# A change to a kernel

A Trainium2 kernel in raw Bass. Each change is traced through the code before it is run; then its result is given, and at the end why.

## The inputs

From the reference program:

~~~python
kernel_name = 'mk_sandwich_d1_jaxref_r4_185ccd'
_drawn_inputs = setup_inputs
def setup_inputs(seed: int=0):
    np.random.seed(seed)
    _w = jnp.asarray
    def _L0_attn_setup():
        import jax, jax.numpy as jnp
        import numpy as np
        EMBED = 1024
        HEADS = 16
        HEAD_DIM = EMBED // HEADS
        ROT = 64
        B, S = (1, 512)
        MASK_VAL = -1000000000.0
        def _rotate_every_two(x):
            r = jnp.stack((x[..., 1::2], x[..., ::2]), axis=-1)
            return r.reshape(x.shape)
        def _fixed_pos_embedding(seq_len, rot_dim):
            inv_freq = 1.0 / 10000.0 ** (jnp.arange(0, rot_dim, 2, dtype=jnp.float32) / rot_dim)
            t = jnp.arange(seq_len, dtype=jnp.float32)
            sinusoid = jnp.einsum('i,j->ij', t, inv_freq)
            return (jnp.sin(sinusoid), jnp.cos(sinusoid))
        def _apply_rotary(x, sin, cos):
            sin = jnp.repeat(sin[None, :, None, :], 2, axis=3)
            cos = jnp.repeat(cos[None, :, None, :], 2, axis=3)
            return x * cos + _rotate_every_two(x) * sin
        key = jax.random.key(seed)
        ks = jax.random.split(key, 5)
        sc = 0.02
        return {'hidden_states': jax.random.normal(ks[0], (B, S, EMBED), jnp.float32), 'Wq': jax.random.normal(ks[1], (EMBED, EMBED), jnp.float32) * sc, 'Wk': jax.random.normal(ks[2], (EMBED, EMBED), jnp.float32) * sc, 'Wv': jax.random.normal(ks[3], (EMBED, EMBED), jnp.float32) * sc, 'Wo': jax.random.normal(ks[4], (EMBED, EMBED), jnp.float32) * sc}
    _L0_attn_in = _L0_attn_setup()
    def _L0_ffn_setup():
        import jax, jax.numpy as jnp
        import numpy as np
        ALPHA = 32
        R = 16
        SCALING = ALPHA / R
        key = jax.random.key(seed)
        k1, k2, k3, k4 = jax.random.split(key, 4)
        B_, S, D = (4, 512, 1024)
        H, r, O = (8, R, 1024)
        x = jax.random.normal(k1, (B_, S, D), dtype=jnp.float32)
        A = jax.random.normal(k2, (H, r, D), dtype=jnp.float32) * 0.02
        Bm = jax.random.normal(k3, (H, O, r), dtype=jnp.float32) * 0.02
        Wr = jax.random.normal(k4, (H, D), dtype=jnp.float32) * 0.02
        br = jnp.zeros((H,), dtype=jnp.float32)
        return {'x': x, 'A': A, 'B': Bm, 'Wr': Wr, 'br': br}
    _L0_ffn_in = _L0_ffn_setup()
    _d = {'L0_attn_hidden_states': _L0_attn_in['hidden_states'], 'L0_attn_Wq': _L0_attn_in['Wq'], 'L0_attn_Wk': _L0_attn_in['Wk'], 'L0_attn_Wv': _L0_attn_in['Wv'], 'L0_attn_Wo': _L0_attn_in['Wo'], 'L0_ffn_A': _L0_ffn_in['A'], 'L0_ffn_B': _L0_ffn_in['B'], 'L0_ffn_Wr': _L0_ffn_in['Wr'], 'L0_ffn_br': _L0_ffn_in['br']}
    _x0 = _d['L0_attn_hidden_states']
    _d['L0_attn_hidden_states'] = jax.random.normal(jax.random.fold_in(jax.random.key(seed), 1), (4, 512, 1024), dtype=_x0.dtype)
    del _x0
    return _d
def setup_inputs(seed=0):
    import zlib
    import numpy as np
    out = dict(_drawn_inputs(seed))
    spreads = {'L0_ffn_br': (0.0, 0.1)}
    factors = {}
    for name, (base, spread) in spreads.items():
        noise = np.random.default_rng([zlib.crc32(name.encode()), seed]).standard_normal(out[name].shape)
        drawn = base * np.exp(spread * noise) if base else spread * noise
        out[name] = jnp.asarray(drawn.astype(out[name].dtype))
    for name, factor in factors.items():
        out[name] = (out[name] * factor).astype(out[name].dtype)
    return out
~~~

## The kernel

This version passes the check below. Parts that the changes do not touch are left out, as marked.

~~~python
from contextlib import ExitStack
import concourse.bass as bass
from concourse import mybir
F32 = mybir.dt.float32
F32R = mybir.dt.float32r
ALU = mybir.AluOpType
ACT = mybir.ActivationFunctionType
AX = mybir.AxisListType
P = 128
EMBED = 1024
SEQ = 512
BATCHES = 4
# ... lines 13 to 15 left out
KC = EMBED // P
# ... lines 17 to 19 left out
HALVES = 2
UNITS = PAIRS * BATCHES
UPH = UNITS // HALVES
GROUP_MM = 3 * KC
MM_STEP = 3 * GROUP_MM // STEPS
TILES = TOKENS // P
EXPERTS = 8
# ... lines 27 to 33 stand in the diff
EPS = 1e-5
MASKED = -1e30
SOFT = 0.5 * DH ** -0.5
CHUNKS = 8
EARLY = TILES // 2
AHEAD = EARLY // 2
PART = KC // 2
def sandwich_kernel(nc, x, wqkv, wo, ar, bt, br, cos, sin, scratch, out):
    with ExitStack() as ctx:
        def sb(stack, name, shape, dt=F32):
            return stack.enter_context(nc.sbuf_tensor(name, shape, dt))
        def sem(name):
            return ctx.enter_context(nc.semaphore(name))
        bank = [ctx.enter_context(nc.psum_tensor(f"bank{i}", [P, 512], F32)) for i in range(8)]
# ... lines 48 to 50 left out
        o_ps = bank[6]
# ... lines 52 to 55 left out
        xT_hi = big_hi[:, :].rearrange("p (b c t) -> p b c t", b=2, c=KC)
        xT_lo = big_lo[:, :].rearrange("p (b c t) -> p b c t", b=2, c=KC)
        wo_hi = big_hi[:, :].rearrange("p (c n) -> p c n", c=KC)
        wo_lo = big_lo[:, :].rearrange("p (c n) -> p c n", c=KC)
# ... lines 60 to 62 left out
        oT_hi = w_hi[:, 0:2, :].rearrange("p i (c t) -> p i c t", c=KC)
        oT_lo = w_lo[:, 0:2, :].rearrange("p i (c t) -> p i c t", c=KC)
        xT_hold = [nc.dram_tensor(f"xT_hold_{n}", (P, KC, 2 * SEQ), F32, kind="Internal").ap() for n in ("hi", "lo")]
        xin = sb(ctx, "xin", [P, 2, EMBED])
        oT = xin[:, :, :].rearrange("p i (c t) -> p i c t", c=KC)
# ... lines 68 to 92 left out
        rsum = sb(sB, "rsum", [P, 4])
        rinv = sb(sB, "rinv", [P, 4])
        o_low = sb(sB, "o_low", [DH, SEQ])
        o_sum = sb(sB, "o_sum", [DH, 2, SEQ])
        xn = sb(sB, "xn", [P, 2, EMBED])
        hold_hi = xin[:, 1, :].rearrange("p (c t) -> p c t", c=KC)
        hold_lo = xn[:, 1, :].rearrange("p (c t) -> p c t", c=KC)
# ... lines 100 to 119 stand in the diff
        linv = sb(sC, "linv", [P, 1])
        score = sb(sC, "score", [P, LOGITS])
        wlow = sb(sC, "wlow", [P, HR])
        wlT_hi = sb(sC, "wlT_hi", [P, P], F32R)
        wlT_lo = sb(sC, "wlT_lo", [P, P], F32R)
        res = sb(sC, "res", [P, 2, EMBED])
        sC.close()
# ... lines 127 to 134 left out
        normed = sem("normed")
        tr_done = sem("tr_done")
        tr_hi = sem("tr_hi")
        tr_lo = sem("tr_lo")
        held = sem("held")
# ... lines 140 to 164 left out
        ffn_in = sem("ffn_in")
        ffn_hi_done = sem("ffn_hi_done")
        ffn_lo_done = sem("ffn_lo_done")
        oT_in = [sem(f"oT_in{i}") for i in range(2)]
        xres_in = [sem(f"xres_in{i}") for i in range(2)]
        oT_hi_done = sem("oT_hi_done")
        oT_lo_done = sem("oT_lo_done")
        y_done = sem("y_done")
        x1_done = sem("x1_done")
        x2t_done = sem("x2t_done")
        x2T_hi_done = sem("x2T_hi_done")
# ... lines 176 to 181 stand in the diff
        wlT_hi_done = sem("wlT_hi_done")
        wlT_lo_done = sem("wlT_lo_done")
        e_done = sem("e_done")
        res_done = sem("res_done")
        out_out = [sem(f"out_out{i}") for i in range(2)]
        gate_dve = sem("gate_dve")
        gate_pool = sem("gate_pool")
# ... lines 189 to 199 left out
        def v_fill(u, half, ahead):
            if ahead:
                return u - 1 + 2 * CHUNKS + 2 * (u - 2)
            return u - 1 + (2 * CHUNKS if half == 0 and isinstance(u, int) and u < 2 else 4 * CHUNKS)
# ... lines 204 to 209 left out
        def ahead_tile(u):
            return u + EARLY - 2
        def x_buffer(n):
            if not isinstance(n, int) or n >= EARLY:
                return xin[:, 0, :], x_in[0], 16 * (n - EARLY // 2)
            if n in (2, 3):
                return prob[:, 2 * n - 4:2 * n - 2, :].rearrange("p a b -> p (a b)"), x_in[n], 16
            return xin[:, n % 2, :], x_in[n % 2], 16 * (n // 2 + (1 if n < 2 else 0))
        def x_bank(batch, c):
            return bank[4 + c % 4] if batch == 0 else tr_ps
        def run_slots(eng, slot):
            for half in range(HALVES):
# ... lines 222 to 230 stand in the diff
                slot(PAIRS - 1, 0, half)
                slot(PAIRS - 1, 1, half)
            slot(PAIRS, 0, 1)
            slot(PAIRS, 1, 1)
        def tiled(t):
            return not isinstance(t, int) or 0 <= t < TILES
        def ln_first(t):
# ... lines 238 to 243 left out
        def _(sp):
            def load_x(n):
                if not isinstance(n, int) or n >= EARLY:
                    sp.wait_ge(normed, n)
                elif n >= 4:
                    sp.wait_ge(normed, n - 1 if n >= 6 else n - 3)
                dst, loaded, _ = x_buffer(n)
                sp.dma_start(dst, x[bass.ds(n * P, P), :]).then_inc(loaded, 16)
            def hold_x(n, fill):
                sp.wait_ge(tr_lo, fill + 3)
                for kept, staged in zip(xT_hold, (hold_hi, hold_lo)):
                    sp.dma_start(kept[:, :, bass.ds((n - EARLY) * P, P)], staged).then_inc(held, 16)
            def load_xT(b):
                sp.wait_ge(held, 32 * EARLY + 32)
# ... lines 258 to 262 left out
            def load_w(m, n, pair):
# ... lines 264 to 268 left out
                sp.dma_start(w_raw[:, m, :], wqkv[m, pair, :, :]).then_inc(w_in[m], 16)
            def store_o(u, pair, b, half, h):
                if real(u):
                    sp.wait_ge(osum_done, 2 * u + h + 1)
                    batch = 2 * half + b
                    sp.dma_start(scratch[2 * pair + h, :, batch * SEQ:(batch + 1) * SEQ],
# ... lines 275 to 298 left out
            load_x(0)
            load_x(1)
            load_w(0, 0, 0)
            load_x(2)
            load_x(3)
# ... lines 304 to 307 left out
            for n in range(4, 6):
                load_x(n)
            def slot(pair, b, half, ahead=False):
                u = 2 * pair + b + UPH * half
                crossing = isinstance(pair, int) and pair == 0
                stored = (PAIRS - 1, half - 1) if crossing else (pair - 1, half)
                more = b == 0 and not (isinstance(u, int) and u >= UNITS - 2)
                n = pair + PAIRS * half + 1
# ... lines 316 to 323 stand in the diff
                if isinstance(u, int) and u == UNITS - 1:
                    for c in range(5):
                        load_wo(c)
                    sp.wait_ge(normed, TILES)
                    for h in range(2):
                        sp.wait_ge(o_out[h], 16 * UPH)
                    load_oT(0, 0)
                    load_oT(1, 1)
                if isinstance(u, int) and u == UNITS + 1:
                    load_oT(2, 0)
                    load_oT(3, 1)
                if isinstance(u, int) and u == 0:
                    load_x(6)
                store_o(u - 2, stored[0], b, stored[1], 0)
                if isinstance(u, int) and u == 0:
# ... lines 339 to 344 stand in the diff
                store_o(u - 2, stored[0], b, stored[1], 1)
                if ahead:
                    hold_x(ahead_tile(u), v_fill(u, half, ahead))
            run_slots(sp, slot)
            sp.wait_ge(pv_done, HEADS * BATCHES)
            for h in range(2):
                sp.wait_ge(o_out[h], 16 * UNITS)
# ... lines 352 to 358 stand in the diff
                if more and late(t, 2):
                    load_oT(t + 2, i)
                if tiled(t - 2):
                    sp.wait_ge(res_done, t - 1)
                    sp.dma_start(out[bass.ds((t - 2) * P, P), :], res[:, i, :]).then_inc(out_out[i], 16)
                if more:
# ... lines 365 to 367 left out
            with sp.Fori(2, TILES - 4, 2) as t:
# ... lines 369 to 375 left out
        def _(pool):
# ... lines 377 to 392 left out
            def w_pairs(m, n):
# ... lines 394 to 399 left out
                pool.tensor_tensor(w_sum[:, 0:EMBED:2], even, odd, ALU.add)
                pool.tensor_tensor(w_sum[:, 1:EMBED:2], even, odd, ALU.subtract).then_inc(w_sum_done[m], 1)
            def w_low(m, n):
                pool.wait_ge(w_hi_done[m], n + 1)
                src = w_sum[:, :] if m < 2 else w_raw[:, m, :]
                pool.tensor_tensor(w_lo[:, m, :], src, w_hi[:, m, :].bitcast(F32), ALU.subtract
# ... lines 406 to 410 left out
            def slot(pair, b, half, ahead=False):
                u = 2 * pair + b + UPH * half
                n = pair + PAIRS * half
                for s in range(STEPS):
                    divide(u, s)
                    if s == 1 and b == 0 and real(u) and late(n, 1):
                        w_low(2, n)
                    if b == 1 and not (isinstance(u, int) and u >= UNITS - 1):
                        if s in (2, 5):
                            w_pairs(s // 5, n + 1)
                        if s in (4, 7):
                            w_low(s // 7, n + 1)
                    if isinstance(u, int) and u == UNITS - 1 and s in (4, 7):
                        oT_low(s // 7, s // 7)
                    if isinstance(u, int) and u == UNITS and s % 2:
                        pool.wait_ge(wo_hi_done, s + 1)
                        pool.tensor_tensor(wo_lo[:, s, :], wo_raw[s % 5], wo_hi[:, s, :].bitcast(F32), ALU.subtract
                                           ).then_inc(wo_lo_done[1], 1)
            def oT_low(t, i):
                pool.wait_ge(oT_hi_done, t + 1)
                pool.tensor_tensor(oT_lo[:, i, :, :], oT[:, i, :, :], oT_hi[:, i, :, :].bitcast(F32), ALU.subtract
                                   ).then_inc(oT_lo_done, 1)
            run_slots(pool, slot)
            def turn(t, i):
                if tiled(t - 2):
                    pool.wait_ge(normed, ln_third(t - 2) + 1)
                    pool.tensor_tensor(res[:, i, :], res[:, i, :], x1[:, i, :], ALU.add).then_inc(res_done, 1)
# ... lines 438 to 443 left out
            with pool.Fori(4, TILES - 2, 2) as t:
# ... lines 445 to 449 left out
        def _(act):
            def ln_start(n):
                act.wait_ge(ln_dve, LN_STEPS * n + 1)
                act.activation(lnv[:, :], ve[:, :], ACT.Ln).then_inc(ln_act, 1)
                act.wait_ge(ln_act, 2 * n + 1)
                act.activation(r0[:, :], lnv[:, :], ACT.Exp, scale=-0.5).then_inc(ln_act, 1)
            def ln_rstd(n):
                ln_start(n)
                act.wait_ge(ln_dve, LN_STEPS * n + LN_STEPS)
            def normal(dst, src):
                return act.activation(dst, src, ACT.Identity, bias=nmr[:, 0:1], scale=rstd[:, 0:1])
            def x_normal(n):
                act.wait_ge(ln_dve, LN_STEPS * (n + 1))
                if isinstance(n, int) and n >= 2:
                    act.wait_ge(tr_done, x_fill((n - 2) // 4, 2 * ((n - 2) % 4) + 1) + 1)
                normal(xn[:, n % 2 if isinstance(n, int) else 0, :], x_buffer(n)[0]).then_inc(normed, 1)
            def x_chunk(batch, c):
                act.wait_ge(tr_done, x_fill(batch, c) + 1)
                dst = xT_hi[:, batch % 2, 4 * (c % 2):4 * (c % 2) + 4, P * (c // 2):P * (c // 2) + P]
                act.activation(dst, x_bank(batch, c)[:, :].rearrange("p (c t) -> p c t", c=4), ACT.Copy).then_inc(tr_hi, 1)
            def hold_chunk(u, c, fill):
                act.wait_ge(tr_done, fill + c + 2)
                if c == 0:
                    act.wait_ge(held, 32 * (u - 1))
                act.activation(hold_hi[:, PART * c:PART * c + PART, :].bitcast(F32R),
                               tr_ps[:, :].rearrange("p (c t) -> p c t", c=PART), ACT.Copy).then_inc(tr_hi, 1)
            def w_high(m, n):
# ... lines 477 to 482 left out
                act.activation(w_hi[:, m, :], w_sum[:, :] if m < 2 else w_raw[:, m, :], ACT.Copy).then_inc(w_hi_done[m], 1)
            def exponent(u, s):
                a, q, g = trailing(u, s, 1)
                if real(a):
                    n = P * (q % QT + 1)
                    act.wait_ge(neg_done, g + 1)
                    act.activation(prob[:, q % 4, 0:n], prob[:, q % 4, 0:n], ACT.Exp, scale=-1.0,
                                   bias=nmax[:, q % 4:q % 4 + 1], accum_out=rsum[:, q % 4:q % 4 + 1]
                                   ).then_inc(exp_done, 1)
            def pt_high(u, s):
                a, q, g = trailing(u, s, 3)
                if real(a):
# ... lines 495 to 498 left out
                    act.activation(pT_hi[:, h, 0:i + 1, P * i:P * i + P],
                                   pt_ps[q % 2][:, 0:P * (i + 1)].rearrange("p (j t) -> p j t", j=i + 1),
                                   ACT.Copy).then_inc(pt_hi_done, 1)
            def q_high(u, b):
# ... lines 503 to 505 left out
                for h in range(2):
                    own = slice(DH * h, DH * h + DH)
                    act.activation(q_hl[own, b, h, :], rot[own, :], ACT.Copy).then_inc(qk_hi_done, 1)
            def k_high(u, b, h):
                own = slice(DH * h, DH * h + DH)
                act.wait_ge(rot_done, 2 * u + 2)
                act.activation(k_hh[own, b, h, :], rot[own, :], ACT.Copy).then_inc(qk_hi_done, 1)
            def v_raw(u, b):
                act.wait_ge(grp_done, 3 * u + 3)
                act.activation(raw[:, :], grp_ps[b][:, :], ACT.Copy).then_inc(v_read, 1)
            def v_high(u, b, fill):
# ... lines 517 to 519 left out
                act.activation(v_hl[:, b, :, :, 0:DH].rearrange("p j h d -> p (j h) d"),
                               tr_ps[:, :].rearrange("p (j d) -> p j d", d=DH), ACT.Copy).then_inc(tr_hi, 1)
            def o_lower(a, h):
# ... lines 523 to 526 left out
                act.activation(o_low[:, :], o_ps[DH:2 * DH, :], ACT.Copy).then_inc(olow_done, 1)
            def slot(pair, b, half, ahead=False):
                u = 2 * pair + b + UPH * half
                n = pair + PAIRS * half
                fill = v_fill(u, half, ahead)
                for s in range(STEPS):
                    tiles, chunks = x_turns(u, s)
                    exponent(u, s)
                    if s == 0 and real(u - 1):
                        v_raw(u - 1, 1 - b)
                    if s == 1 and real(u - 2):
                        o_lower(u - 2, 0)
                    if s == 5 and real(u - 2):
                        o_lower(u - 2, 1)
                    if s == 2 and real(u - 1):
# ... lines 542 to 548 stand in the diff
                        if s == 0 and b == 0 and late(n, 1):
                            w_high(2, n)
                        if s == 3:
                            q_high(u, b)
                        if s == 6:
                            k_high(u, b, 0)
                            k_high(u, b, 1)
                        if b == 1 and not (isinstance(u, int) and u == UNITS - 1):
                            if s == 3:
                                w_high(0, n + 1)
                            if s == 6:
                                w_high(1, n + 1)
                    for c in chunks:
# ... lines 562 to 568 stand in the diff
                    if isinstance(u, int) and u == UNITS - 1 and s in (3, 6):
                        act.wait_ge(grp_done, 3 * u + s // 3)
                        oT_high(s // 6, s // 6, 16)
                    if isinstance(u, int) and u == UNITS:
                        if s == 0:
                            act.wait_ge(grp_done, 3 * UNITS)
                        wo_high(s)
                    if isinstance(u, int) and u == UNITS + 1 and s == 5:
                        ln_start(ln_first(0))
            def wo_high(c):
                act.wait_ge(wo_in[c % 5], 16 * (c // 5 + 1))
                act.activation(wo_hi[:, c, :], wo_raw[c % 5], ACT.Copy).then_inc(wo_hi_done, 1)
            def oT_high(t, i, count):
# ... lines 582 to 584 left out
                act.activation(oT_hi[:, i, :, :], oT[:, i, :, :], ACT.Copy).then_inc(oT_hi_done, 1)
# ... lines 586 to 594 left out
            run_slots(act, slot)
            def x2T_high(t, k):
# ... lines 597 to 599 left out
                act.activation(x2T_hi[:, 4 * k:4 * k + 4, :], tr_ps[:, :].rearrange("p (c t) -> p c t", c=4),
                               ACT.Copy).then_inc(x2T_hi_done, 1)
            def turn(t, i):
# ... lines 603 to 607 left out
                if tiled(t - 2):
                    act.wait_ge(ln_dve, LN_STEPS * (ln_third(t - 2) + 1))
                    if late(t, 4):
                        act.wait_ge(out_out[i], 8 * (t - i) - 16)
                    for k in range(2):
                        done = normal(res[:, i, 512 * k:512 * k + 512], pt_ps[k][:, :])
                    done.then_inc(normed, 1)
                if middle:
                    x2T_high(t - 1, 1)
# ... lines 617 to 624 stand in the diff
                    if isinstance(t, int) and t == 0:
                        act.wait_ge(pv_done, HEADS * BATCHES)
                        act.wait_ge(osum_done, HEADS * BATCHES)
                    for k in range(2):
                        done = normal(z[:, 512 * k:512 * k + 512], y_ps[i][k][:, :])
                    done.then_inc(normed, 1)
                if tiled(t + 2) and not (isinstance(t, int) and t >= TILES - 2):
                    oT_high(t + 2, i, 8 * (t + 2 - i) + 16)
                if middle:
                    act.wait_ge(wlt_done, t)
                    if late(t, 2):
                        act.wait_ge(e_done, t - 1)
                    act.activation(wlT_hi[:, :], o_ps[:, WLT:WLT + P], ACT.Copy).then_inc(wlT_hi_done, 1)
                if tiled(t):
                    ln_rstd(ln_second(t))
# ... lines 640 to 646 stand in the diff
            turn(2, 0)
            turn(3, 1)
            with act.Fori(4, TILES - 2, 2) as t:
                turn(t, 0)
                turn(t + 1, 1)
            for t in range(TILES - 2, TILES + 2):
                turn(t, t % 2)
        @block.vector
        def _(dve):
# ... lines 656 to 662 left out
            def ln_variance(n):
# ... lines 664 to 667 left out
                dve.tensor_scalar(ve[:, :], mv[:, 1:2], EPS, None, ALU.add).then_inc(ln_dve, 1)
            def ln_scale(n):
# ... lines 670 to 674 left out
                dve.tensor_scalar(cc[:, :], rr[:, :], -0.5, 1.5, ALU.mult, ALU.add).then_inc(ln_dve, 1)
                if late(n, 1):
                    dve.wait_ge(normed, n)
# ... lines 678 to 682 left out
            def x_stats(n):
                tile, loaded, count = x_buffer(n)
                dve.wait_ge(loaded, count)
                ln_stats([tile[:, 0:512], tile[:, 512:1024]])
            def x_variance(n):
                x_stats(n)
                ln_variance(n)
            def x_chunk(batch, c):
# ... lines 691 to 693 left out
                dve.tensor_tensor(xT_lo[at], x_bank(batch, c)[:, :].rearrange("p (c t) -> p c t", c=4),
                                  xT_hi[at].bitcast(F32), ALU.subtract).then_inc(tr_lo, 1)
            def hold_chunk(u, c, fill):
# ... lines 697 to 700 left out
                dve.tensor_tensor(hold_lo[at].bitcast(F32R), tr_ps[:, :].rearrange("p (c t) -> p c t", c=PART),
                                  hold_hi[at], ALU.subtract).then_inc(tr_lo, 1)
            def negate(u, s):
                a, q, g = trailing(u, s, 1)
                if real(a):
# ... lines 706 to 710 left out
                    dve.tensor_tensor_reduce(prob[:, q % 4, 0:n], sc_ps[q % 2][:, 0:n], mask[:, SEQ - n:SEQ],
                                             -SOFT, 3e38, ALU.add, ALU.min, nmax[:, q % 4:q % 4 + 1]
# ... lines 713 to 720 left out
            def pt_low(u, s):
                a, q, g = trailing(u, s, 3)
                if real(a):
# ... lines 724 to 726 left out
                    dve.tensor_tensor(pT_lo[at], pt_ps[q % 2][:, 0:P * (i + 1)].rearrange("p (j t) -> p j t", j=i + 1),
                                      pT_hi[at].bitcast(F32), ALU.subtract).then_inc(pt_lo_done, 1)
# ... lines 729 to 735 left out
            def q_low(u, b, h):
                own, other = slice(DH * h, DH * h + DH), slice(DH * (1 - h), DH * (1 - h) + DH)
                dve.wait_ge(qk_hi_done, 4 * u + 1 + h)
                dve.tensor_tensor(q_hl[other, b, h, :], rot[own, :], q_hl[own, b, h, :].bitcast(F32),
                                  ALU.subtract).then_inc(qk_lo_done, 1)
            def k_low(u, b, h):
                own, other = slice(DH * h, DH * h + DH), slice(DH * (1 - h), DH * (1 - h) + DH)
                dve.wait_ge(qk_hi_done, 4 * u + 3 + h)
                dve.tensor_tensor(k_lo[own, b, h, :], rot[own, :], k_hh[own, b, h, :].bitcast(F32), ALU.subtract)
                dve.tensor_copy(k_hh[other, b, h, :], k_hh[own, b, h, :]).then_inc(qk_lo_done, 1)
            def v_low(b, fill):
                dve.wait_ge(tr_hi, fill + 1)
                dve.tensor_tensor(v_hl[:, b, :, :, DH:2 * DH].rearrange("p j h d -> p (j h) d"),
                                  tr_ps[:, :].rearrange("p (j d) -> p j d", d=DH),
                                  v_hl[:, b, :, :, 0:DH].rearrange("p j h d -> p (j h) d").bitcast(F32),
                                  ALU.subtract).then_inc(tr_lo, 1)
            def o_add(a, h):
# ... lines 753 to 755 left out
                dve.tensor_tensor(o_sum[:, h, :], o_ps[0:DH, :], o_low[:, :], ALU.add).then_inc(osum_done, 1)
            def slot(pair, b, half, ahead=False):
                u = 2 * pair + b + UPH * half
                fill = v_fill(u, half, ahead)
                for s in range(STEPS):
                    tiles, chunks = x_turns(u, s)
                    negate(u, s)
                    if real(u):
                        if s in (3, 6):
                            rotate(u, b, s // 6)
                    if s == 1 and real(u - 2):
                        o_add(u - 2, 0)
                    if s == 6 and real(u - 2):
                        o_add(u - 2, 1)
                    invert(u, s)
                    if s == 2 and real(u - 1):
                        v_low(1 - b, fill)
                    pt_low(u, s)
                    if s == 0 and real(u - 1):
                        k_low(u - 1, 1 - b, 1)
                    if real(u):
                        if s in (4, 5):
                            q_low(u, b, s - 4)
                        if s == 7:
                            k_low(u, b, 0)
                    for t in x_ready(u, s):
                        ln_scale(t)
                    for t in tiles:
# ... lines 784 to 792 stand in the diff
                    if isinstance(u, int) and u == UNITS and s % 2 == 0:
                        dve.wait_ge(wo_hi_done, s + 1)
                        dve.tensor_tensor(wo_lo[:, s, :], wo_raw[s % 5], wo_hi[:, s, :].bitcast(F32), ALU.subtract
                                          ).then_inc(wo_lo_done[0], 1)
                    if isinstance(u, int) and u == UNITS + 1 and s == 5:
                        y_variance(0, 0)
            def y_variance(t, i):
# ... lines 800 to 805 left out
            dve.tensor_reduce(sign[:, :], ident[:, 1:P:2], AX.X, ALU.add).then_inc(rope_set, 1)
            dve.wait_ge(rope_set, 1)
            dve.tensor_scalar(sign[:, :], sign[:, :], -2.0, 1.0, ALU.mult, ALU.add).then_inc(rope_set, 1)
            x_variance(0)
            x_stats(1)
            for n in range(6):
# ... lines 812 to 820 left out
                if n == 1:
                    dve.wait_ge(tables_in, 32)
                    dve.wait_ge(rope_set, 2)
                    dve.scalar_tensor_tensor(out=rope[:, :], in0=raw[:, :], scalar=sign[:, 0:1], in1=rope[:, :],
                                             op0=ALU.mult, op1=ALU.add).then_inc(rope_set, 1)
            run_slots(dve, slot)
            def turn(t, i):
# ... lines 828 to 831 left out
                if middle:
                    for k in range(2):
                        dve.wait_ge(x2T_hi_done, 2 * (t - 1) + k + 1)
                        dve.tensor_tensor(x2T_lo[:, 4 * k:4 * k + 4, :],
                                          tr_ps[:, :].rearrange("p (c t) -> p c t", c=4),
                                          x2T_hi[:, 4 * k:4 * k + 4, :].bitcast(F32), ALU.subtract
                                          ).then_inc(x2T_lo_done, 1)
                if tiled(t) and late(t, 1):
                    y_variance(t, i)
# ... lines 841 to 862 stand in the diff
                    dve.wait_ge(normed, ln_first(t) + 1)
                    dve.wait_ge(xres_in[i], 8 * (t - i) + 16)
                    if late(t, 2):
                        dve.wait_ge(res_done, t - 1)
                    if isinstance(t, int) and t == 0:
# ... lines 868 to 873 stand in the diff
                    dve.tensor_tensor(wlT_lo[:, :], o_ps[:, WLT:WLT + P], wlT_hi[:, :].bitcast(F32), ALU.subtract
                                      ).then_inc(wlT_lo_done, 1)
                if tiled(t):
                    dve.wait_ge(x1_done, t + 1)
# ... lines 878 to 884 stand in the diff
            turn(0, 0)
            turn(1, 1)
            turn(2, 0)
            turn(3, 1)
            with dve.Fori(4, TILES - 2, 2) as t:
                turn(t, 0)
# ... lines 891 to 894 left out
        def _(pe):
            def products(dst, terms, first, last):
                for n, (lhsT, rhs) in enumerate(terms):
                    mm = pe.matmul(dst, lhsT, rhs, start=first and n == 0, stop=last and n == len(terms) - 1)
                return mm
            def x_chunk(batch, c):
                f = x_fill(batch, c)
                pe.wait_ge(normed, 4 * batch + c // 2 + 1)
# ... lines 903 to 906 left out
                for k in range(4):
                    col = P * (4 * (c % 2) + k)
                    last = pe.transpose(x_bank(batch, c)[:, P * k:P * k + P], xn[:, c // 2 % 2, col:col + P], ident[:, :])
                last.then_inc(tr_done, 1)
            def hold_chunk(u, c, fill):
                pe.wait_ge(normed, ahead_tile(u) + 1)
                pe.wait_ge(tr_hi, fill + c + 1)
                pe.wait_ge(tr_lo, fill + c + 1)
                for k in range(PART):
                    col = P * (PART * c + k)
                    last = pe.transpose(tr_ps[:, P * k:P * k + P], xn[:, 0, col:col + P], ident[:, :])
                last.then_inc(tr_done, 1)
            def v_turn(u, fill):
# ... lines 920 to 922 left out
                for k in range(QT):
                    last = pe.transpose(tr_ps[:, P * k:P * k + P], raw[:, P * k:P * k + P], ident[:, :])
                last.then_inc(tr_done, 1)
            def project(u, b, n, half, first, count):
# ... lines 927 to 946 left out
            def scores(u, s, b):
                a, q, g = trailing(u, s, 1)
                if real(a):
# ... lines 950 to 957 left out
                    products(sc_ps[q % 2][:, kc], [(q_hl[:, ab, h, qc], k_hh[:, ab, h, kc]),
                                                   (q_hl[:, ab, h, qc], k_lo[:, ab, h, kc])], True, True
                             ).then_inc(s_done, 1)
            def turn_probs(u, s):
                a, q, g = trailing(u, s, 3)
                if real(a):
# ... lines 964 to 967 left out
                    for j in range(q % QT + 1):
                        last = pe.transpose(pt_ps[q % 2][:, P * j:P * j + P], prob[:, q % 4, P * j:P * j + P],
                                            ident[:, :])
                    last.then_inc(t_done, 1)
            def attend(a, b, h, fill):
                if real(a):
# ... lines 974 to 981 left out
                    for j in range(QT):
                        cols = slice(P * j, SEQ)
                        v = v_hl[:, b, j, h, :]
                        last = products(o_ps[:, cols], [(v, pT_hi[:, h, j, cols]), (v, pT_lo[:, h, j, cols])],
                                        j == 0, j == QT - 1)
                    last.then_inc(pv_done, 1)
            def y_half(t, i, k, c0, c1):
                if k == 0 and c0 == 0:
# ... lines 990 to 994 left out
                    if late(t, 2):
                        pe.wait_ge(normed, ln_first(t - 2) + 1)
                for c in range(c0, c1):
# ... lines 998 to 1001 left out
                    last = products(y_ps[i][k][:, :], [(oT_hi[:, i, c, :], wo_hi[:, c, cols]),
                                                       (oT_lo[:, i, c, :], wo_hi[:, c, cols]),
                                                       (oT_hi[:, i, c, :], wo_lo[:, c, cols])], c == 0, c == KC - 1)
                if k == 1 and c1 == KC:
                    last.then_inc(y_done, 1)
            def slot(pair, b, half, ahead=False):
                u = 2 * pair + b + UPH * half
                n = pair + PAIRS * half
                fill = v_fill(u, half, ahead)
                for s in range(STEPS):
                    third = MM_STEP // 3
                    def project_third(k):
                        if real(u):
                            project(u, b, n, half, MM_STEP * s + third * k, third)
                    project_third(0)
                    if s == 2 and real(u - 1):
                        v_turn(u - 1, fill)
                    scores(u, s, b)
                    project_third(1)
                    turn_probs(u, s)
                    project_third(2)
                    if s == 0:
                        attend(u - 2, b, 0, fill)
                    if s == 4:
                        attend(u - 2, b, 1, None)
                    _, chunks = x_turns(u, s)
                    for c in chunks:
                        x_chunk(1, c)
                    if ahead and s in (5, 6):
                        hold_chunk(u, s - 5, fill)
                    if isinstance(u, int) and STEPS * u + s in range(STEPS * UNITS + 2, STEPS * UNITS + KC + 2):
                        c = STEPS * (u - UNITS) + s - 2
                        y_half(0, 0, 0, c, c + 1)
                        y_half(0, 0, 1, c, c + 1)
# ... lines 1036 to 1039 left out
            run_slots(pe, slot)
            pe.wait_ge(neg_done, STEPS * UNITS)
            pe.wait_ge(osum_done, HEADS * BATCHES)
            def x2_turn(t, k):
                if k == 0:
                    pe.wait_ge(normed, ln_second(t) + 1)
# ... lines 1046 to 1048 left out
                for c in range(4):
                    last = pe.transpose(tr_ps[:, P * c:P * c + P], xn2[:, P * (4 * k + c):P * (4 * k + c) + P],
                                        ident[:, :])
                last.then_inc(x2t_done, 1)
            def low_rank(t):
                if isinstance(t, int) and t == 0:
                    pe.wait_ge(ffn_lo_done, 2)
                if late(t, 1):
                    pe.wait_ge(wlT_hi_done, t)
                    pe.wait_ge(wlT_lo_done, t)
                for c in range(KC):
# ... lines 1060 to 1067 stand in the diff
                pe.wait_ge(wlT_lo_done, t + 1)
                if late(t, 1):
                    pe.wait_ge(normed, ln_third(t - 1) + 1)
                for k in range(2):
                    cols = slice(512 * k, 512 * k + 512)
                    last = products(pt_ps[k][:, :], [(wlT_hi[:, :], bt_hi[:, cols]), (wlT_lo[:, :], bt_hi[:, cols]),
                                                     (wlT_hi[:, :], bt_lo[:, cols])], True, True)
                last.then_inc(e_done, 1)
            def turn(t, i):
# ... lines 1077 to 1080 left out
                if tiled(t - 2):
                    pe.wait_ge(wlow_done, t - 1)
                    pe.transpose(o_ps[:, WLT:WLT + P], wlow[:, :], ident[:, :]).then_inc(wlt_done, 1)
                if running:
                    y_half(t, i, 0, 5, KC)
# ... lines 1086 to 1095 left out
                if running:
                    y_half(t, i, 1, 7, KC)
# ... lines 1098 to 1103 left out
            with pe.Fori(4, TILES - 2, 2) as t:
# ... lines 1105 to 1108 left out
def kernel(L0_attn_hidden_states, L0_attn_Wq, L0_attn_Wk, L0_attn_Wv, L0_attn_Wo, L0_ffn_A, L0_ffn_B, L0_ffn_Wr,
# ... lines 1110 to 1113 left out
    def pair_blocks(w):
        w = np.asarray(w).reshape(KC, P, PAIRS, P)
        return w.transpose(2, 1, 0, 3).reshape(PAIRS, P, KC * P)
    wqkv = np.ascontiguousarray(np.stack([pair_blocks(w) for w in (L0_attn_Wq, L0_attn_Wk, L0_attn_Wv)]))
    a = np.asarray(L0_ffn_A).reshape(HR, EMBED)
    ar = np.concatenate([a, np.asarray(L0_ffn_Wr)], axis=0).T.reshape(KC, P, ARW).transpose(1, 0, 2)
    bt = np.asarray(L0_ffn_B).transpose(0, 2, 1).reshape(HR, EMBED)
    br = np.tile(np.asarray(L0_ffn_br)[None, :], (P, 1))
    inv = (np.float32(1.0) / np.float32(10000.0) ** (np.arange(0, DH, 2, dtype=np.float32) / np.float32(DH)))
    angle = np.tile(np.repeat(inv.astype(np.float32), 2), 2)[:, None] * np.arange(SEQ, dtype=np.float32)[None, :]
    arrays = {
# ... lines 1125 to 1129 left out
        "br": np.ascontiguousarray(br),
# ... lines 1131 to 1137 left out
    sandwich_kernel(nc, args["x"], args["wqkv"], args["wo"], args["ar"], args["bt"], args["br"], args["cos"],
# ... lines 1139 to 1141 left out
~~~

## The check

Each version is built for the chip and then run in the instruction-level simulator with its race detector on. The run must end, and the outputs must be finite and agree with the reference within bounds. A version can fail by a data race, a semaphore race, a deadlock, NaN or inf, wrong values, a read of memory that it has not written, or a refusal by the build. The simulator fills memory that was never written with NaN and refuses most reads of bytes that still belong to an earlier tile.

## Change 1, to the kernel above

~~~diff
--- before.py
+++ after.py
@@ -27,7 +27,7 @@
 RANK = 16
 HR = EXPERTS * RANK
 LOGITS = EXPERTS
-WLT = 256
+WLT = 384
 LN_STEPS = 5
 ARW = HR + LOGITS
 SCORE_SCALE = float(EXPERTS) * (32.0 / RANK)
@@ -100,20 +100,22 @@
         wo_raw = [w_raw[:, 0, :], w_raw[:, 1, :], w_raw[:, 2, :], xn[:, 0, :], xn[:, 1, :]]
         sB.close()
         sC = ExitStack()
-        ar_hi = sb(sC, "ar_hi", [P, KC, ARW], F32R)
-        ar_lo = sb(sC, "ar_lo", [P, KC, ARW], F32R)
+        ar_hl = sb(sC, "ar_hl", [P, KC, 2 * ARW], F32R)
+        ar_hi = ar_hl[:, :, 0:ARW]
+        ar_lo = ar_hl[:, :, ARW:2 * ARW]
         bt_hi = sb(sC, "bt_hi", [P, EMBED], F32R)
         bt_lo = sb(sC, "bt_lo", [P, EMBED], F32R)
         ar_raw = sb(sC, "ar_raw", [P, KC, ARW])
         bt_raw = sb(sC, "bt_raw", [P, EMBED])
-        br_sb = sb(sC, "br_sb", [P, LOGITS])
+        br_sb = sb(sC, "br_sb", [P, ARW])
         xres = sb(sC, "xres", [P, 2, EMBED])
         x1 = sb(sC, "x1", [P, 2, EMBED])
         z = sb(sC, "z", [P, EMBED])
         xn2 = sb(sC, "xn2", [P, EMBED])
         x2T_hi = sb(sC, "x2T_hi", [P, KC, P], F32R)
         x2T_lo = sb(sC, "x2T_lo", [P, KC, P], F32R)
-        logit = sb(sC, "logit", [P, LOGITS])
+        low_lo = sb(sC, "low_lo", [P, ARW])
+        low = sb(sC, "low", [P, ARW])
         lmax = sb(sC, "lmax", [P, 1])
         lexp = sb(sC, "lexp", [P, LOGITS])
         lsum = sb(sC, "lsum", [P, 1])
@@ -176,6 +178,7 @@
         x2T_lo_done = sem("x2T_lo_done")
         low_done = sem("low_done")
         soft_dve = sem("soft_dve")
+        br_zeroed = sem("br_zeroed")
         soft_exp = sem("soft_exp")
         wlow_done = sem("wlow_done")
         wlt_done = sem("wlt_done")
@@ -222,9 +225,11 @@
                 slot(0, 0, half)
                 slot(0, 1, half)
                 if half == 0:
-                    with eng.Fori(1, AHEAD + 1) as pair:
+                    with eng.Fori(1, AHEAD) as pair:
                         slot(pair, 0, half, True)
                         slot(pair, 1, half, True)
+                    slot(AHEAD, 0, half, True)
+                    slot(AHEAD, 1, half, True)
                 with eng.Fori(1 if half else AHEAD + 1, PAIRS - 1) as pair:
                     slot(pair, 0, half)
                     slot(pair, 1, half)
@@ -316,8 +321,6 @@
                 nxt = (pair + 1) % PAIRS if isinstance(pair, int) else pair + 1
                 if isinstance(u, int) and u in (UPH - 1, UPH):
                     load_xT(u - UPH + 1)
-                if ahead:
-                    load_x(ahead_tile(u))
                 if more:
                     load_w(0, n, nxt)
                     load_w(1, n, nxt)
@@ -339,6 +342,8 @@
                     load_x(7)
                 if more:
                     load_w(2, n, nxt)
+                if (ahead or (isinstance(u, int) and u == 1)) and not (isinstance(u, int) and u == 2 * AHEAD + 1):
+                    load_x(ahead_tile(u) + 1)
                 if isinstance(u, int) and u == UNITS:
                     for c in range(5, KC):
                         load_wo(c)
@@ -352,7 +357,7 @@
             load_xres(0, 0)
             sp.dma_start(ar_raw[:, :, :], ar).then_inc(ffn_in, 16)
             sp.dma_start(bt_raw[:, :], bt).then_inc(ffn_in, 16)
-            sp.dma_start(br_sb[:, :], br).then_inc(ffn_in, 16)
+            sp.dma_start(br_sb[:, HR:ARW], br).then_inc(ffn_in, 16)
             load_xres(1, 1)
             def turn(t, i):
                 more = tiled(t + 2) and not (isinstance(t, int) and t >= TILES - 2)
@@ -542,7 +547,7 @@
                         v_high(u - 1, 1 - b, fill)
                     for t in x_ready(u, s):
                         ln_start(t)
-                    if ahead and s == 4:
+                    if ahead and s == 2:
                         ln_start(ahead_tile(u))
                     pt_high(u, s)
                     if real(u):
@@ -562,7 +567,7 @@
                         x_chunk(1, c)
                     for t in x_ready(u, s):
                         x_normal(t)
-                    if ahead and s == 4:
+                    if ahead and s == 2:
                         x_normal(ahead_tile(u))
                     if ahead and s in (5, 6):
                         hold_chunk(u, s - 5, fill)
@@ -617,8 +622,8 @@
                 if tiled(t) and late(t, 1):
                     ln_start(ln_first(t))
                 if middle:
-                    act.wait_ge(soft_dve, 5 * (t - 1) + 2)
-                    act.activation(lexp[:, :], logit[:, :], ACT.Exp, bias=lmax[:, 0:1],
+                    act.wait_ge(soft_dve, 5 * (t - 1) + 3)
+                    act.activation(lexp[:, :], low[:, HR:ARW], ACT.Exp, bias=lmax[:, 0:1],
                                    accum_out=lsum[:, 0:1]).then_inc(soft_exp, 1)
                 if tiled(t):
                     act.wait_ge(ln_dve, LN_STEPS * (ln_first(t) + 1))
@@ -640,7 +645,7 @@
                     normal(xn2[:, :], x1[:, i, :]).then_inc(normed, 1)
                 if isinstance(t, int) and t == 0:
                     act.wait_ge(ffn_in, 48)
-                    act.activation(ar_hi[:, :, :], ar_raw[:, :, :], ACT.Copy).then_inc(ffn_hi_done, 1)
+                    act.activation(ar_hi, ar_raw[:, :, :], ACT.Copy).then_inc(ffn_hi_done, 1)
                     act.activation(bt_hi[:, :], bt_raw[:, :], ACT.Copy).then_inc(ffn_hi_done, 1)
             turn(0, 0)
             turn(1, 1)
@@ -784,9 +789,9 @@
                         x_variance(t)
                     for c in chunks:
                         x_chunk(1, c)
+                    if ahead and s == 0:
+                        x_variance(ahead_tile(u))
                     if ahead and s == 2:
-                        x_variance(ahead_tile(u))
-                    if ahead and s == 4:
                         ln_scale(ahead_tile(u))
                     if ahead and s in (5, 6):
                         hold_chunk(u, s - 5, fill)
@@ -841,22 +846,27 @@
                 if middle:
                     m = 5 * (t - 1)
                     dve.wait_ge(low_done, t)
-                    dve.tensor_tensor(logit[:, :], o_ps[:, HR:ARW], br_sb[:, :], ALU.add).then_inc(soft_dve, 1)
+                    if isinstance(t, int) and t == 1:
+                        dve.wait_ge(br_zeroed, 1)
+                        dve.wait_ge(ffn_in, 48)
+                    dve.tensor_tensor(low_lo[:, :], o_ps[:, ARW:2 * ARW], br_sb[:, :], ALU.add).then_inc(soft_dve, 1)
                     dve.wait_ge(soft_dve, m + 1)
-                    dve.tensor_reduce(lmax[:, :], logit[:, :], AX.X, ALU.max, negate=True).then_inc(soft_dve, 1)
+                    dve.tensor_tensor(low[:, :], o_ps[:, 0:ARW], low_lo[:, :], ALU.add).then_inc(soft_dve, 1)
+                    dve.wait_ge(soft_dve, m + 2)
+                    dve.tensor_reduce(lmax[:, :], low[:, HR:ARW], AX.X, ALU.max, negate=True).then_inc(soft_dve, 1)
                 if tiled(t):
                     ln_scale(ln_first(t))
                 if middle:
                     dve.wait_ge(soft_exp, t)
                     dve.reciprocal(linv[:, :], lsum[:, :]).then_inc(soft_dve, 1)
-                    dve.wait_ge(soft_dve, m + 3)
+                    dve.wait_ge(soft_dve, m + 4)
                     dve.tensor_scalar(score[:, :], lexp[:, :], linv[:, 0:1], SCORE_SCALE, ALU.mult, ALU.mult
-                                      ).then_inc(soft_dve, 2)
+                                      ).then_inc(soft_dve, 1)
                     dve.wait_ge(soft_dve, m + 5)
                     if late(t, 2):
                         dve.wait_ge(wlt_done, t - 1)
                     dve.tensor_tensor(wlow[:, :].rearrange("p (h r) -> p h r", h=EXPERTS),
-                                      o_ps[:, 0:HR].rearrange("p (h r) -> p h r", h=EXPERTS),
+                                      low[:, 0:HR].rearrange("p (h r) -> p h r", h=EXPERTS),
                                       score[:, :].rearrange("p (h o) -> p h o", o=1).to_broadcast([P, EXPERTS, RANK]),
                                       ALU.mult).then_inc(wlow_done, 1)
                 if tiled(t):
@@ -868,6 +878,7 @@
                         dve.wait_ge(pv_done, HEADS * BATCHES)
                         for h in range(2):
                             dve.wait_ge(o_out[h], 16 * UNITS)
+                        dve.memset(br_sb[:, 0:HR], 0.0).then_inc(br_zeroed, 1)
                     dve.tensor_tensor(x1[:, i, :], z[:, :], xres[:, i, :], ALU.add).then_inc(x1_done, 1)
                 if middle:
                     dve.wait_ge(wlT_hi_done, t)
@@ -878,7 +889,7 @@
                     layernorm(ln_second(t), [x1[:, i, 0:512], x1[:, i, 512:1024]])
                 if isinstance(t, int) and t == 0:
                     dve.wait_ge(ffn_hi_done, 2)
-                    dve.tensor_tensor(ar_lo[:, :, :], ar_raw[:, :, :], ar_hi[:, :, :].bitcast(F32), ALU.subtract
+                    dve.tensor_tensor(ar_lo, ar_raw[:, :, :], ar_hi.bitcast(F32), ALU.subtract
                                       ).then_inc(ffn_lo_done, 1)
                     dve.tensor_tensor(bt_lo[:, :], bt_raw[:, :], bt_hi[:, :].bitcast(F32), ALU.subtract
                                       ).then_inc(ffn_lo_done, 1)
@@ -1060,8 +1071,8 @@
                     if c % 4 == 0:
                         pe.wait_ge(x2T_hi_done, 2 * t + c // 4 + 1)
                         pe.wait_ge(x2T_lo_done, 2 * t + c // 4 + 1)
-                    last = products(o_ps[:, 0:ARW], [(x2T_hi[:, c, :], ar_hi[:, c, :]), (x2T_lo[:, c, :], ar_hi[:, c, :]),
-                                                     (x2T_hi[:, c, :], ar_lo[:, c, :])], c == 0, c == KC - 1)
+                    pe.matmul(o_ps[:, 0:2 * ARW], x2T_hi[:, c, :], ar_hl[:, c, :], start=c == 0, stop=False)
+                    last = pe.matmul(o_ps[:, 0:ARW], x2T_lo[:, c, :], ar_hi[:, c, :], start=False, stop=c == KC - 1)
                 last.then_inc(low_done, 1)
             def experts(t):
                 pe.wait_ge(wlT_hi_done, t + 1)
~~~

### Trace

**Step 1. Hunks, in order.**
- `WLT` 256 to 384: columns of `o_ps` (bank 6) used for the `wlow` transpose.
- `ar_hi`/`ar_lo` become slices of `ar_hl` [P, 8, 272]; `br_sb` is [P, 136]; `logit` is replaced by `low_lo` and `low`, each [P, 136].
- New semaphore `br_zeroed`.
- `run_slots`: the ahead loop covers pairs 1 to AHEAD-1, and pair AHEAD is peeled as a Python integer.
- SP: `load_x(ahead_tile(u))` becomes `load_x(ahead_tile(u) + 1)`, one unit earlier and later in the slot. The `br` DMA goes into columns 128:136.
- ACT: `ln_start`/`x_normal` of the ahead tile move from s == 4 to s == 2; the exp reads `low` after `soft_dve` m+3; `ar_hi` loses its indexing.
- DVE: `x_variance` at s == 0, `ln_scale` at s == 2; new two-part sum, renumbered `soft_dve`, a memset of `br_sb[:, 0:HR]`, and an `ar_lo` index change.
- PE: `low_rank` issues two matmuls per chunk instead of three.

**Step 2. `o_ps` layout.** ARW = 136, so the wide matmul writes columns 0:272, and `WLT` covers 384:512. Both fit 512 fp32, one bank, without overlap. N = 272 is below 512.

**Step 3. Accumulation.** Is the narrow matmul's flag right? At c = 0 the wide matmul has `start=True`, which clears the bank's bits and sets columns 0:272. The narrow one follows with `start=False` and adds into 0:136. Columns 136:272 collect hi·lo, columns 0:136 collect hi·hi plus lo·hi. The sum of the two halves equals the old three terms. Columns 136:272 never see a `stop=True` of their own; the Trainium skill's PSUM page states that the last-matmul flag has no observable effect on hardware. A whole group lies on the PE queue between `WLT` transposes in the printed order, and a transpose's flag clears bits, not data.

**Step 4. New softmax chain.** Per tile `soft_dve` counts: `low_lo` 1, `low` 2, `lmax` 3, reciprocal 4, `score` 5. The waits are m+1, m+2, ACT on 5(t-1)+3, m+4, m+5. At t = 1 these are 1, 2, 3, 4, 5; at t = 2 they start at 6. Each DVE instruction takes only one PSUM tensor (`o_ps`), the other being SBUF. `low` is rewritten on the next tile after `dve.wait_ge(soft_exp, t)` has covered the ACT read. The new total per tile is still 5, so the numbering holds.

**Step 5. `br_sb`.** Who writes columns 0:128? The memset at t == 0, after the `pv_done` and `o_out` waits. Columns 128:136 come from the DMA, counted by `ffn_in` 48. The first read at t == 1 waits for `br_zeroed` 1 and `ffn_in` 48. The bytes written are disjoint, so this closes. `low_rank(t)` overwrites `o_ps` only after `wlT_hi_done` and `wlT_lo_done` reach t, which follow the DVE reads of the earlier tile through `wlow_done`. Growth of the stack is about 1.5 KiB; its total cannot be formed because lines 68 to 92 are left out.

**Step 6. Earlier loads.** TILES = 2048/128 = 16, EARLY = 8, AHEAD = 4, `ahead_tile(u)` = u + 6. At u = 1 SP loads tile 8, at u = 2 tile 9, at u = 8 tile 15; u = 9 is excluded. Each waits `normed >= n`. For tile 9 that is 9, given by ACT's `x_normal(8)` at u = 2, s = 2. Tile 8 was loaded at u = 1, so no cycle arises. The count for tile 8 is 16·(8-4) = 64, the fourth load on `x_in[0]` after tiles 0, 4, 6. `x_buffer` gives `xin[:, 0, :]` in both the integer and the symbolic form.

**Step 7. Moved normalization.** Does `x_normal` at s == 2 overwrite `xn[:, 0, :]` too early? PE's last reads for unit u-1 end in `tr_done`, which ACT's `hold_chunk` at u-1, c = 1 waits for (`fill + c + 2`). That is before u, s = 2 on ACT. For symbolic tiles the write is safe.

**Step 8. The peeled pair.** Slot(4, 0) gives u = 8, and slot(4, 1) gives u = 9, both now Python integers. Which code branches on integer type? `v_fill` takes the ahead branch either way. `x_normal` does branch:
`if isinstance(n, int) and n >= 2: act.wait_ge(tr_done, ...)` and
`normal(xn[:, n % 2 if isinstance(n, int) else 0, :], x_buffer(n)[0])`.
In the loop n was symbolic and always used slot 0. Now n = 14 gives slot 0, but n = 15 gives 15 % 2 = 1, so ACT writes `xn[:, 1, :]`.

The extra `tr_done` wait names `x_fill(3, 1)` and `x_fill(3, 3)`; `x_fill` is left out, so its value is not asserted. If it counts eight chunks per batch, the wants are 26 and 28, while `v_fill` at u = 8 is 7 + 16 + 12 = 35, already passed. It would not block.

**Step 9. What `xn[:, 1, :]` holds then.** `hold_lo = xn[:, 1, :]...`. DVE's `hold_chunk` for u = 8 fills it at s = 5, 6, and SP's `hold_x` at the end of slot 8 starts `sp.dma_start(kept[...], staged).then_inc(held, 16)` from it. Is ACT's write at u = 9, s = 2 ordered after that DMA read? The wait that guards the staging buffers is `act.wait_ge(held, 32 * (u - 1))` in ACT's `hold_chunk`, reached at u = 9 only at s = 5, with 256. The latest earlier one, at u = 8, asked for 224 and covers only the hold of u = 7.

Another of ACT's printed waits before the write is `ln_dve`. It chains to DVE's work on tile 15, which waits for the load of tile 15; SP issued that load in slot 8 ahead of `hold_x`, so it implies nothing about `held`. A wait for an earlier `tr_done` count does not cover the DMA either. The DMA read of `hold_lo` and the ACT write to the same 4 KiB are therefore unordered by the printed lines.

**Step 10. Value consequence.** PE's `hold_chunk` at u = 9 waits `normed >= 16` and transposes `xn[:, 0, col:col + P]`, which still holds tile 14. DVE then overwrites `xn[:, 1, :]`. Tile 15's transposed activations would therefore be those of tile 14, so the last 128 tokens get wrong attention even if timing separates the accesses of step 9. The numbers stay finite.

**Step 11. Remaining places.** `ar_hi` and `ar_lo` as slices keep their [P, 8, 136] shape for the ACT copy and the DVE subtract. `ar_hl[:, c, :]` is contiguous over 272. `ffn_hi_done` and `ffn_lo_done` counts are unchanged. Nothing further appears.

**Step 12. Weighing.** Two faults come from the peeled u = 9: an unordered ACT write against the in-flight hold DMA, and stale data for tile 15. The race is met first, during unit 9, and the detector works on ordering; the wrong values would only show at the final comparison. The forecast is a data race, with wrong values as the fallback should the detector not see it.

Verdict before the run: it fails with a data race (chance of passing: 3 in 100).

### Result

The version failed with a data race.

~~~text
RaceCondition: Single-core race (core 0)
WRITE(xn) without proper synchronization with prior op READ(xn) that updates held to 256, but this WRITE only waited on held >= 224. The prior op is SDMA packets on HWDGE queue of SP (qSPDynamicHW) engines 0,1,2,3,4,5,6,7,8,9,10,11,12,13,14,15 (#63 on engine 0).
Prior Instruction I-216 :  SP DMACopy out=[dt.float32@xT_hold_lo_set+768:[[1024, 1024], [1, 1], [1, 128]]] in=[dt.float32@xn_set+1024:[[2048, 128], [128, 8], [1, 128]]] queue=qSPDynamicHW mode=Copy oob_is_err=True cce_op=AluOpType.bypass single_packet=False ant_dge_precooked=False  update:S[held]+=16
Current Instruction I-1856 : ACT Activation wait:S[tr_done]>=28 out=[dt.float32@xn_set+1024:[[2048, 128], [1, 1024]]] in=[dt.float32@xin_set:[[2048, 128], [1, 1024]], dt.float32@nmr_set:[[1, 128], [1, 1]], dt.float32@rstd_set:[[1, 128], [1, 1]], 0] func=ActivationFunctionType.Identity  update:S[normed]++1
~~~

## Trying a fix

Steps 8 and 9 found it: `I-1856` is `x_normal(15)` at u = 9, writing `xn_set+1024`, where `I-216` still reads `hold_lo`; ACT covered `held >= 224`, not 256. Both integer tests in `x_normal` must exclude ahead tiles, restoring buffer 0, which PE transposes (step 10).

~~~diff
--- before.py
+++ after.py
@@ -466,7 +466,8 @@
             def x_normal(n):
                 act.wait_ge(ln_dve, LN_STEPS * (n + 1))
-                if isinstance(n, int) and n >= 2:
+                early = isinstance(n, int) and n < EARLY
+                if early and n >= 2:
                     act.wait_ge(tr_done, x_fill((n - 2) // 4, 2 * ((n - 2) % 4) + 1) + 1)
-                normal(xn[:, n % 2 if isinstance(n, int) else 0, :], x_buffer(n)[0]).then_inc(normed, 1)
+                normal(xn[:, n % 2 if early else 0, :], x_buffer(n)[0]).then_inc(normed, 1)
             def x_chunk(batch, c):
                 act.wait_ge(tr_done, x_fill(batch, c) + 1)
~~~

Tiles 14 and 15 now take `xn[:, 0, :]`, the buffer that PE reads. Its reuse at u = 9 is covered by ACT's `hold_chunk` at u = 8, which waited for `tr_done` 38; the dropped wait asked only 28. Tiles 0 to 7 are unchanged. The remaining risk lies in the second phase, which the race may have hidden: `br_sb` in reused space, the wide accumulation without a stop flag, and the left-out lines. A pass is likely. Chance of passing: 82 in 100.

The patched version passed the check.

The pass confirms the index test: tile 15 goes back to `xn[:, 0, :]`, the half that PE transposes, so the patch cures the fault and gives up no part of the change; it was not run on a chip. "Both integer tests in `x_normal` must exclude ahead tiles" is too strong: only the index had to, as the dropped wait of 28 was already covered. No run tested that hunk alone.

## Why change 1 failed

The rule comes from the code and the message: a write to a staging half must be ordered after the DMA that still reads it, here by that DMA's `held` count. Before the change every ahead tile was symbolic in the Fori loop, so `isinstance(n, int)` was false and ACT wrote half 0, never `hold_lo`. A chip would be harmed: PE would transpose tile 14's data for tile 15 whatever the timing (not run).

The trace in hindsight. The forecast was right. Step 8 decided it by finding the integer branch, and step 9 tied the write to the in-flight DMA with the right counts. Step 8's count of 28 for tile 15 rested on the left-out `x_fill`; the message's `tr_done` wait settles it. The space total in step 5 could not be formed, and the patched version settles it for the build. Step 10's second fault follows from the printed code; the patched version does not have it.

To carry over. When an iteration is peeled from a dynamic loop, search every helper it calls for `isinstance(..., int)` tests and recompute the buffer that each one picks for the new integer. Then check who still reads that buffer and which count proves the read finished.
